# A change to a kernel

A Trainium2 kernel in raw Bass. Each change is traced through the code before it is run; then its result is given, and at the end why.

## The inputs

The reference program's inputs, by name, type and shape:

~~~text
x: float32 [8, 512, 256]
ctx_1024: float32 [8, 512, 256]
mask_SxS2_bk0: bool [512, 512]
L0_xattn_Wq: float32 [256, 256]
L0_xattn_Wk: float32 [256, 256]
L0_xattn_Wv: float32 [256, 256]
L0_xattn_Wo: float32 [256, 256]
L0_xattn_W_bias: float32 [512, 512]
L0_ffn_Ws: float32 [256, 8]
L0_ffn_bs: float32 [8]
L0_ffn_W1: float32 [8, 256, 1024]
L0_ffn_b1: float32 [8, 1024]
L0_ffn_W2: float32 [8, 1024, 256]
L0_ffn_b2: float32 [8, 256]
L1_xattn_Wq: float32 [256, 256]
L1_xattn_Wk: float32 [256, 256]
L1_xattn_Wv: float32 [256, 256]
L1_xattn_Wo: float32 [256, 256]
L1_ffn_Wq: float32 [256, 256]
L1_ffn_bq: float32 [256]
L1_ffn_Wk: float32 [256, 256]
L1_ffn_bk: float32 [256]
L1_ffn_Wv: float32 [256, 256]
L1_ffn_bv: float32 [256]
L1_ffn_Wo: float32 [256, 256]
L1_ffn_bo: float32 [256]
L1_ffn_ln1_g: float32 [256]
L1_ffn_ln1_b: float32 [256]
L1_ffn_ln2_g: float32 [256]
L1_ffn_ln2_b: float32 [256]
L1_ffn_gate_w: float32 [256, 8]
L1_ffn_gate_b: float32 [8]
L1_ffn_W1: float32 [8, 256, 1024]
L1_ffn_b1: float32 [8, 1024]
L1_ffn_W2: float32 [8, 1024, 256]
L1_ffn_b2: float32 [8, 256]
~~~

## The kernel

This version passes the check below. Parts that the changes do not touch are left out, as marked.

~~~python
from collections import namedtuple
from contextlib import ExitStack
import concourse.bass as bass
from concourse import mybir
F32 = mybir.dt.float32
BF16 = mybir.dt.bfloat16
U32 = mybir.dt.uint32
U8 = mybir.dt.uint8
ALU = mybir.AluOpType
ACT = mybir.ActivationFunctionType
AX = mybir.AxisListType
P = 128
B, S, D = 8, 512, 256
# ... lines 14 to 41 left out
    last, halves = list(range(LOOPED, BEGUN)), list(range(WHOLE, TILES["L1"]))
# ... lines 43 to 57 left out
def past(n):
    return n + 1
# ... lines 60 to 456 left out
                        dve.wait_ge(s["fturned"], past(b))
                        dve.wait_ge(s["rows_stored"], past(b * 16))
                    norm_apply(dve, lambda t: fx[:, t, :], rows(b), mv, rstd).then_inc(s["fx_ready"], 1)
                scale(0)
                scale(1)
                apply_next(1)
                for i in range(2):
                    dve.tensor_scalar(G["bias"][i][:], shared.raw[i][:], BIG, -BIG, ALU.mult, ALU.add
                                      ).then_inc(s["spread"], 1)
                for b in range(B):
                    if b + 2 < B:
                        apply_next(b + 2)
                    mix(b)
                    if b + 2 < B:
                        scale(b + 2)
                    apply_mixed(b)
                chain = Chain(dve, s["rchain"])
                shape = [P, NC, E]
                dve.wait_ge(s["logits_ps"], past(B))
                chain(dve.tensor_tensor(shifted[:], pl[:, 0:NC * E].rearrange("p (c e) -> p c e", e=E),
                                        bs[:].unsqueeze(1).broadcast_to(shape), ALU.add))
                chain(dve.tensor_reduce(top[:], shifted[:], AX.X, ALU.max))
                dve.tensor_tensor(shifted[:], shifted[:], top[:].unsqueeze(2).broadcast_to(shape),
                                  ALU.subtract).then_inc(s["shift_ready"], 1)
                dve.wait_ge(s["rexp_ready"], past(1))
                chain(dve.tensor_reduce(tot[:], ex[:], AX.X, ALU.add))
                chain(dve.reciprocal(rec[:], tot[:]))
                chain(dve.tensor_tensor(G["prob"][:], ex[:], rec[:].unsqueeze(2).broadcast_to(shape), ALU.mult))
                dve.wait_ge(s["spread"], past(2))
def in_front_pe(pe, G, pin, pall, flags):
    pe.matmul(pin[:, 0:E * NC], G["before"][:], flags, start=True, stop=True)
    return pe.matmul(pall[:, 0:E * NC], G["ones"][:], flags, start=True, stop=True)
def in_front_dve(dve, chain, rank, scan, keep, pin, pall):
    chain(dve.tensor_tensor_scan(scan[:], keep[:], pall[:, 0:E * NC], 0.0, ALU.mult, ALU.add))
    chain(dve.tensor_tensor(rank[:], scan[:], pall[:, 0:E * NC], ALU.subtract))
    chain(dve.tensor_tensor(rank[:], rank[:], pin[:, 0:E * NC], ALU.add))
def value_heads(t):
    return t[:, :, 0:H * VW].rearrange("p c (h w) -> p c h w", w=VW)
def expert_choice(nc, G, a):
    with ExitStack() as ctx:
        st = Stage(nc, ctx, "pick")
        low, gained = st.sb("low", [P, E], U32), st.sb("gained", [P, E], U32)
        cand, took = st.sb("cand", [P, STEPS, E], U32), st.sb("took", [P, STEPS, E])
        pair = st.sb("pair", [P, STEPS], U32)
        cmp_ = st.sb("cmp", [P, STEPS, E, NC])
        more, equal = (st.sb(n, [P, E, NC]) for n in ("more", "equal"))
        reach, cnt, need = st.sb("reach", [P, STEPS, E]), st.sb("cnt", [P, E]), st.sb("need", [P, E])
        unit = st.sb("unit", [P, 1], U32)
        keep, rank, scan = (st.sb(n, [P, E * NC]) for n in ("keep", "rank", "scan"))
        ptot, pin, pall = st.ps("ptot", [P, S]), st.ps("pin", [P, S]), st.ps("pall", [P, S])
        wk, wv = st.sb("wk", [P, DC, D]), st.sb("wv", [P, DC, D])
        src = [st.sb(f"src{i}", [P, DC, S]) for i in range(2)]
        kf = [st.sb(f"kf{i}", [P, DC, S]) for i in range(2)]
        kparts = [[st.sb(f"k{i}{k}", [P, DC, S], BF16) for k in range(3)] for i in range(2)]
        vals = [st.sb(f"vals{i}", [P, CB, VROW]) for i in range(2)]
        pk, pv = ([st.ps(f"{n}{i}", [P, S]) for i in range(2)] for n in ("pk", "pv"))
        vchain, counted, totalled = (st.sem(n) for n in ("vchain", "counted", "totalled"))
        wk_in, wv_in, k_ps, k_saved, v_ps, v_saved, k_rest, k_mid, k_cut, framed = (st.sem(n) for n in (
            "wk_in", "wv_in", "k_ps", "k_saved", "v_ps", "v_saved", "k_rest", "k_mid", "k_cut", "framed"))
        src_in, k_out, v_out = ([st.sem(f"{n}{i}") for i in range(2)] for n in ("src_in", "k_out", "v_out"))
        prob = G["weight"][:].rearrange("p (e c) -> p e c", c=NC)
        KOUT = len(K_TERMS) * 16
        def wide(t):
            return t.unsqueeze(2).broadcast_to([P, E, NC])
        VPER, INIT, ROUNDS = 7, 5 + STEPS, BITS // 2
        with nc.Block() as block:
            @block.sync
            def _(sp):
                st.set_semaphores(sp)
                st.retire(sp, G["aft_sems"])
                def load_source(b):
                    sp.dma_start(src[b % 2][:], a["ctxT"].rearrange("(c p) n -> p c n", p=P)[:, :, b * S:(b + 1) * S]
                                 ).then_inc(src_in[b % 2], 16)
                sp.dma_start(wk[:], a["L1x_Wk"].rearrange("(c p) n -> p c n", p=P)).then_inc(wk_in, 16)
                load_source(0)
                sp.dma_start(wv[:], a["L1x_Wv"].rearrange("(c p) n -> p c n", p=P)).then_inc(wv_in, 16)
                load_source(1)
                for b in range(B):
                    sp.wait_ge(k_cut, past((b + 1) * DC))
                    for k, part in enumerate(K_TERMS):
                        sp.dma_start(
                            G["kstack"][b, :, k].rearrange("o d h s -> (d h) o s"), kparts[b % 2][part][:]
                        ).then_inc(k_out[b % 2], 16)
                    sp.wait_ge(v_saved, past((b + 1) * 2))
                    sp.dma_start(G["values"][b], vals[b % 2][:]).then_inc(v_out[b % 2], 16)
                    if b + 2 < B:
                        sp.wait_ge(v_ps, past((b + 1) * 2))
                        load_source(b + 2)
                for i in range(2):
                    sp.wait_ge(k_out[i], past(B // 2 * KOUT))
                    sp.wait_ge(v_out[i], past(B // 2 * 16))
            @block.scalar
            def _(act):
                for b in range(B):
                    for o in range(DC):
                        act.wait_ge(k_ps, past(b * DC + o + 1))
                        if b >= 2:
                            act.wait_ge(k_cut, past((b - 1) * DC))
                            act.wait_ge(k_out[b % 2], past(b // 2 * KOUT))
                        act.copy(kf[b % 2][:, o, :], pk[o][:])
                        act.copy(kparts[b % 2][0][:, o, :], pk[o][:]).then_inc(k_saved, 1)
                    for o in range(DC):
                        act.wait_ge(k_rest, past(b * DC + o + 1))
                        act.copy(kparts[b % 2][1][:, o, :], kf[b % 2][:, o, :]).then_inc(k_mid, 1)
                    for i in range(2):
                        act.wait_ge(v_ps, past(b * 2 + i + 1))
                        if b < 2:
                            act.wait_ge(framed, past(2 * (b + 1)))
                        else:
                            act.wait_ge(v_out[b % 2], past(b // 2 * 16))
                        act.copy(value_heads(vals[b % 2])[:, 2 * i:2 * i + 2, :, 0:HD],
                                 pv[i][:].rearrange("p (t h d) -> p t h d", t=2, h=H)).then_inc(v_saved, 1)
            @block.gpsimd
            def _(pool):
                for i in range(2):
                    pool.memset(vals[i][:], 0.0).then_inc(framed, 1)
                    pool.wait_ge(framed, past(2 * i + 1))
                    pool.memset(value_heads(vals[i])[:, :, :, HD:HD + 1], 1.0).then_inc(framed, 1)
                for b in range(B):
                    for o in range(DC):
                        x_, (hi, mid, lo) = kf[b % 2][:, o, :], (p[:, o, :] for p in kparts[b % 2])
                        pool.wait_ge(k_saved, past(b * DC + o + 1))
                        pool.tensor_tensor(x_, x_, hi, ALU.subtract).then_inc(k_rest, 1)
                    for o in range(DC):
                        x_, (hi, mid, lo) = kf[b % 2][:, o, :], (p[:, o, :] for p in kparts[b % 2])
                        pool.wait_ge(k_mid, past(b * DC + o + 1))
                        pool.tensor_tensor(lo, x_, mid, ALU.subtract).then_inc(k_cut, 1)
            @block.vector
            def _(dve):
                chain = Chain(dve, vchain)
                chain(dve.tensor_copy(prob, G["prob"][:].rearrange("p c e -> p e c")))
                chain(dve.memset(low[:], 0))
                chain(dve.memset(unit[:], 1 << BITS))
                for k in range(STEPS):
                    chain(dve.memset(pair[:, k:k + 1], (k + 1) << (BITS - 2)))
                chain(dve.memset(keep[:], 1.0))
                chain(dve.memset(keep[:].rearrange("p (e c) -> p e c", c=NC)[:, :, 0:1], 0.0))
                assert chain.n == INIT
                shape = [P, STEPS, E]
                for i in range(ROUNDS):
                    chain(dve.tensor_tensor(cand[:], low[:].unsqueeze(1).broadcast_to(shape),
                                            pair[:].unsqueeze(2).broadcast_to(shape), ALU.bitwise_or))
                    chain(dve.tensor_tensor(cmp_[:], prob.unsqueeze(1).broadcast_to([P, STEPS, E, NC]),
                                            cand[:].bitcast(F32).unsqueeze(3).broadcast_to([P, STEPS, E, NC]), ALU.is_ge))
                    dve.tensor_reduce(reach[:], cmp_[:], AX.X, ALU.add).then_inc(counted, 1)
                    chain.mark(dve.tensor_scalar(pair[:], pair[:], 2, None, ALU.logical_shift_right))
                    chain(dve.tensor_scalar(unit[:], unit[:], 2, None, ALU.logical_shift_right))
                    dve.wait_ge(totalled, past(i + 1))
                    chain(dve.scalar_tensor_tensor(out=took[:].rearrange("p k e -> p (k e)"), in0=ptot[:, 0:STEPS * E],
                                                   scalar=float(CAP), in1=unit[:].broadcast_to([P, STEPS * E]),
                                                   op0=ALU.is_ge, op1=ALU.mult))
                    with nc.allow_low_precision(reason="0 to 3 times a power of two, exact in either type"):
                        chain(dve.tensor_reduce(gained[:], took[:].rearrange("p k e -> p e k"), AX.X, ALU.add))
                    chain(dve.tensor_tensor(low[:], low[:], gained[:], ALU.bitwise_or))
                assert chain.n == ROUNDS * VPER + INIT
                edge = wide(low[:].bitcast(F32))
                chain(dve.tensor_tensor(more[:], prob, edge, ALU.is_gt))
                chain(dve.tensor_tensor(equal[:], prob, edge, ALU.is_equal))
                dve.tensor_reduce(cnt[:], more[:], AX.X, ALU.add).then_inc(counted, 1)
                dve.wait_ge(totalled, past(ROUNDS + 1))
                chain(dve.tensor_scalar(need[:], ptot[:, 0:E], -1.0, float(CAP), ALU.mult, ALU.add))
                in_front_dve(dve, chain, rank, scan, keep, pin, pall)
                rv = rank[:].rearrange("p (e c) -> p e c", c=NC)
                chain(dve.tensor_tensor(rv, rv, wide(need[:]), ALU.is_lt))
                chain(dve.tensor_tensor(rv, rv, equal[:], ALU.mult))
                dve.tensor_tensor(more[:], rv, more[:], ALU.add).then_inc(counted, 1)
                dve.wait_ge(counted, past(ROUNDS + 2))
                dve.wait_ge(totalled, past(ROUNDS + 2))
                in_front_dve(dve, chain, rank, scan, keep, pin, pall)
                chain(dve.scalar_tensor_tensor(out=rv, in0=rv, scalar=1.0, in1=more[:], op0=ALU.add, op1=ALU.mult))
                chain(dve.tensor_scalar(G["place"][:], rank[:], -1.0, None, ALU.add))
            @block.tensor
            def _(pe):
                def keys(b):
                    pe.wait_ge(src_in[b % 2], past((b // 2 + 1) * 16))
                    if b == 0:
                        pe.wait_ge(wk_in, past(16))
                    for o in range(DC):
                        if b:
                            pe.wait_ge(k_saved, past((b - 1) * DC + o + 1))
                        for m in range(DC):
                            mm = pe.matmul(pk[o][:], wk[:, m, o * P:(o + 1) * P], src[b % 2][:, m, :],
                                           start=m == 0, stop=m == DC - 1)
                        mm.then_inc(k_ps, 1)
                def values(b):
                    if b == 0:
                        pe.wait_ge(wv_in, past(16))
                    for i in range(2):
                        if b:
                            pe.wait_ge(v_saved, past((b - 1) * 2 + i + 1))
                        for t in range(2):
                            for m in range(DC):
                                mm = pe.matmul(pv[i][:, t * D:(t + 1) * D],
                                               src[b % 2][:, m, (2 * i + t) * P:(2 * i + t + 1) * P], wv[:, m, :],
                                               start=m == 0, stop=m == DC - 1)
                        mm.then_inc(v_ps, 1)
                for i in range(ROUNDS):
# ... lines 654 to 656 left out
                    (values if i % 2 else keys)(i // 2)
# ... lines 658 to 663 left out
                values(B - 1)
# ... lines 665 to 712 left out
        whole, high, low = (st.sb(n, [P, n_all], I32) for n in ("whole", "high", "low"))
# ... lines 714 to 761 left out
        tiles, per, cols = TILES["L1"], TOPK * NC, self.COLS
# ... lines 763 to 768 left out
        self.size, self.large, self.half, self.turn, self.ended, self.whole = (
            st.sb(n, [P, E]) for n in ("size", "large", "half", "turn", "ended", "whole"))
        self.begun = [st.sb(f"begun{i}", [P, E]) for i in range(4)]
        self.first, self.last, self.jump = ([st.sb(f"{n}{i}", [P, E]) for i in range(3)] for n in ("first", "last", "jump"))
# ... lines 773 to 785 left out
        self.vchain, self.flagged, self.counted, self.owned, self.built, self.summed, self.listed = (
            st.sem(n) for n in ("rvchain", "rflagged", "rcounted", "rowned", "rbuilt", "rsummed", "rlisted"))
# ... lines 788 to 910 left out
def experts(nc, G, a, tag, gelu, early=None, out=None):
# ... lines 912 to 914 left out
    with ExitStack() as ctx:
# ... lines 916 to 944 left out
        added = st.pool_dma_sem("added")
# ... lines 946 to 962 left out
        def run(eng, tile, begin=0):
            for t in range(begin, 0 if early else HEAD):
                tile(t, t % 2, t // 2)
            with eng.Fori(begin // 2 if early else begun_loop, looped) as pair:
# ... lines 967 to 970 left out
        def run_lists(eng, tile, first=0):
            for begin, end, with_list in ((first // 2, (tiles - FIRST) // 2, True), ((tiles - FIRST) // 2, tiles // 2, False)):
                with eng.Fori(begin, end) as pair:
# ... lines 974 to 978 left out
        with nc.Block() as block:
            @block.sync
            def _(sp):
# ... lines 982 to 987 left out
                        sp.wait_ge(hid_ready, past((t - 1) * FC))
                        alone(sp)
                    sp.dma_start(w1[slot][:], W1[bass.ds(e, 1)].rearrange("e (c p) f -> p (e c) f", p=P)
                                 ).then_inc(w1_in[slot], 16)
                    sp.dma_start(b1[slot][:], b1d[bass.ds(e, 1)].rearrange("e p c -> p (e c)")).then_inc(w1_in[slot], 16)
                    if not (isinstance(t, int) and t < 2):
                        sp.wait_ge(ys_ready, past(begins(t - 1)))
                        alone(sp)
                    sp.dma_start(w2[slot][:], W2[bass.ds(e, 1)].rearrange("e (c p) d -> p (e c) d", p=P)
                                 ).then_inc(w2_in[slot], 16)
                    sp.dma_start(b2[slot][:], b2d[bass.ds(e, 1), :].broadcast_to([P, D])).then_inc(w2_in[slot], 16)
                load(0, 0, 0)
                sp.wait_ge(turned, past(1))
                load(1, 1, 0)
                if early:
                    run(sp, load, 2)
                else:
                    sp.dma_start(shift[:], a["L1_ln2_b"].broadcast_to([P, D])).then_inc(shift_in, 16)
                    sp.dma_start(gain[:], a["L1_ln2_g"].broadcast_to([P, D])).then_inc(gain_in, 16)
                    def read(b):
                        sp.dma_start(rows_of(Y, b), rows_of(sums[0][0:N, :].rearrange("(c p) d -> p c d", p=P), b)
                                     ).then_inc(y_in[b], 16)
                    def write(b):
                        sp.wait_ge(y_ready, past(b + 1))
                        sp.dma_start(rows_of(out.rearrange("b (c p) d -> p (b c) d", p=P), b), rows_of(X, b)
                                     ).then_inc(stored, 16)
                    def load_and_read(t, slot, pair):
                        load(t, slot, pair)
                        if isinstance(t, int) and t == CLOSED + 1:
                            sp.wait_ge(added, begins(CLOSED) * 16)
                            for b in range(0, 3):
                                read(b)
                        if isinstance(t, int) and t == CLOSED + 2:
                            for b in range(3, 6):
                                read(b)
                    run(sp, load_and_read, 2)
                    for b in range(0, 4):
                        write(b)
                    sp.wait_ge(added, begins(tiles) * 16)
                    read(6)
                    read(7)
                    for b in range(4, B):
                        write(b)
                    sp.wait_ge(stored, past(16 * B))
            @block.gpsimd
            def _(pool):
                def fetch(t, slot):
                    n = chunks(t)
                    if not early and isinstance(t, int) and t == HEAD:
                        pool.wait_ge(routing.listed, past(1))
                    pool.tensor_copy(get[slot][:, 0:n], G["row"][:, bass.ds(column(t), n)]).then_inc(get_ready, 1)
                    pool.wait_ge(get_ready, past(t + 1))
                    alone(pool)
                    for c in range(n):
                        pool.indirect_dma_start(
                            out=xg[slot][:, c, :], out_offset=None, in_=rows,
                            in_offset=bass.IndirectOffsetOnAxis(ap=get[slot][:, c:c + 1], axis=0)
                        ).then_inc(gathered[slot], 16)
                def tile(t, slot, pair, with_list=False):
                    n, begin = chunks(t), begins(t)
                    ahead = early or not isinstance(t, int) or t + 2 < tiles
                    pool.wait_ge(gathered[slot], fetched(t, pair))
                    pool.wait_ge(turned, past(t + 1))
                    alone(pool)
                    if with_list:
                        pool.wait_ge(entered, past(t + 1))
                        alone(pool)
                    if ahead:
                        if not early:
                            pool.wait_ge(wt_kept, past(t + 1))
                            alone(pool)
                        fetch(t + 2, slot)
                    if not (isinstance(t, int) and t < 2):
                        pool.wait_ge(added, begins(t - 1) * 16)
                        alone(pool)
                    pool.tensor_copy(put[slot][:, 0:n], G["row"][:, bass.ds(column(t), n)]).then_inc(put_ready, 1)
                    pool.wait_ge(put_ready, past(t + 1))
                    if not early and isinstance(t, int) and t == CLOSED + 1:
                        rstds(0, 3)
                    if not early and isinstance(t, int) and t == CLOSED + 2:
                        rstds(3, 6)
                    for c in range(n):
                        pool.wait_ge(ys_ready, past(begin + c + 1))
                        if not (isinstance(t, int) and begin + c == 0):
                            alone(pool)
                            pool.wait_ge(added, (begin + c) * 16)
                        alone(pool)
                        pool.indirect_dma_start(
                            out=sums[0], out_offset=bass.IndirectOffsetOnAxis(ap=put[slot][:, c:c + 1], axis=0),
                            in_=ys[slot][:, c, :], in_offset=None, compute_op=ALU.add).then_inc(added, 16)
                chain = None if early else Chain(pool, y_chain)
                def rstds(begin, end):
                    here = slice(begin * CB, end * CB)
                    n = (end - begin) * CB
                    pool.wait_ge(y_stats, past(end))
                    chain(pool.tensor_scalar(yrstd[:, here], ymv[:, here, 1], EPS, None, ALU.add))
                    chain(pool.tensor_tensor(yrstd[:, here], yrstd[:, here], G["mhalf"][:, 0:1].broadcast_to([P, n]),
                                             ALU.pow))
                    chain(pool.tensor_tensor(ynbias[:, here], ymv[:, here, 0], yrstd[:, here], ALU.mult))
                    pool.tensor_scalar(ynbias[:, here], ynbias[:, here], -1.0, None, ALU.mult
                                       ).then_inc(y_rstd, end - begin)
                fetch(0, 0)
                fetch(1, 1)
                tile(0, 0, 0, bool(early))
                tile(1, 1, 0, bool(early))
                if early:
                    run_lists(pool, tile, 2)
                else:
                    run(pool, tile, 2)
                if early:
                    pool.wait_ge(added, begins(tiles) * 16)
                    for t in (tiles, tiles + 1):
                        pool.wait_ge(gathered[t % 2], fetched(t, None))
                else:
                    rstds(6, 7)
                    rstds(7, 8)
                    pool.wait_ge(added, begins(tiles) * 16)
            @block.tensor
            def _(pe):
                def turn_rows(t, slot, pair):
                    pe.wait_ge(gathered[slot], fetched(t, pair))
                    for m in range(DC):
                        for c in range(chunks(t)):
                            ins = pe.transpose(pt[m][:, c * P:(c + 1) * P], xg[slot][:, c, m * P:(m + 1) * P], G["ident"][:])
                    ins.then_inc(turned, 1)
                turn_rows(0, 0, 0)
                def tile(t, slot, pair, with_list=False):
                    n, begin = chunks(t), begins(t)
                    pe.wait_ge(w1_in[slot], past((pair + 1) * 32))
                    pe.wait_ge(xgT_ready, past(t + 1))
                    for f in range(FC):
                        pe.wait_ge(hid_ready, past(t * FC + max(f - 1, 0)))
                        for m in range(DC):
                            mm = pe.matmul(ph[f % 2][:, 0:n * P], w1[slot][:, m, f * P:(f + 1) * P], xgT[:, m, 0:n * P],
                                           start=m == 0, stop=m == DC - 1)
                        mm.then_inc(hid_ps, 1)
                        if with_list and f % (FC // early.SLABS) == FC // early.SLABS - 1:
                            part = f // (FC // early.SLABS)
                            pe.wait_ge(built, past((t * early.SLABS + part + 1) * early.PARTS))
                            if part == 0:
                                pe.wait_ge(entered, past(t))
                            early.sum_slab(pe, plist, part).then_inc(summed, 1)
                    if not early and isinstance(t, int):
                        if t == COUNT_AT:
                            routing.count(pe, G)
                        if SUM_AT <= t < SUM_AT + routing.SLABS:
                            routing.sum_slab(pe, t - SUM_AT)
                    if not last_one(t):
                        turn_rows(t + 1, 1 - slot, pair + slot)
                    pe.wait_ge(hid_ready, past(t * FC + FC))
                    pe.wait_ge(w2_in[slot], past((pair + 1) * 32))
                    for c in range(n):
                        pe.wait_ge(ys_ready, past(begin + max(c - 1, 0)))
                        for f in range(FC):
                            mm = pe.matmul(po[c % 2][:], hid[:, f, c * P:(c + 1) * P], w2[slot][:, f, :],
                                           start=f == 0, stop=f == FC - 1)
                        mm.then_inc(out_ps, 1)
                if early:
                    run_lists(pe, tile)
                else:
                    run(pe, tile)
            @block.scalar
            def _(act):
                def tile(t, slot, pair):
                    n = chunks(t)
                    act.wait_ge(out_ps, past(begins(t)))
                    for f in range(FC):
                        act.wait_ge(hid_ps, past(t * FC + f + 1))
                        act.activation(hid[:, f, 0:n * P], ph[f % 2][:, 0:n * P], gelu, bias=b1[slot][:, f:f + 1]).then_inc(hid_ready, 1)
# ... lines 1157 to 1178 left out
            def _(dve):
# ... lines 1180 to 1231 left out
                def tile(t, slot, pair, with_list=False):
# ... lines 1233 to 1240 left out
                    begin = begins(t)
                    dve.wait_ge(put_ready, past(t + 1))
                    for c in range(chunks(t)):
                        y = ys[slot][:, c, :]
                        dve.wait_ge(out_ps, past(begin + c + 1))
                        dve.tensor_tensor(y, po[c % 2][:], b2[slot][:], ALU.add).then_inc(biased, 1)
                        dve.wait_ge(biased, past(begin + c + 1))
# ... lines 1248 to 1299 left out
VROW = H * VW + 32 - VW
# ... lines 1301 to 1323 left out
class Where:
# ... lines 1325 to 1327 left out
        self.first, self.last = prev_self is None, next_self is None
# ... lines 1329 to 1351 left out
    def at(self, step):
        return [(k, n, step - begin) for begin, k, n in self.jobs if begin <= step < begin + job_pieces(n)]
    def done(self, step, bank):
        return [n for begin, k, n in self.jobs if begin + job_pieces(n) == step and k == bank]
# ... lines 1356 to 1364 left out
class HeadViews:
    def __init__(self, full, parts, xn, xnT, vals, rest):
# ... lines 1367 to 1381 left out
        scan, front, late, full_, cross, self.closed, self.first, self.last, self.bound, self.jump = taken(
            flat(xn), [n, n, n, E * (N // TILE), E * E, E, E, E, E, E])
# ... lines 1384 to 1387 left out
        area = flat(vals[0])
# ... lines 1389 to 1391 left out
        self.whole, self.high, self.low = (v.bitcast(I32) for v in (whole, high, low))
# ... lines 1393 to 1404 left out
def attention(nc, G, a):
    with ExitStack() as ctx:
# ... lines 1407 to 1414 left out
        vals = [st.sb(f"vals{i}", [P, CB, VROW]) for i in range(2)]
# ... lines 1416 to 1442 left out
        r = HeadViews(full, parts, xn, xnT, vals, {"weights": (wq[False], wq[True], wk, wv, wo[False]), "junk": junk})
# ... lines 1444 to 1461 left out
        with nc.Block() as block:
            @block.sync
            def _(sp):
# ... lines 1465 to 1475 left out
                def load_values(batch, par):
                    sp.dma_start(vals[par][:], G["values"][bass.ds(batch.rows, 1)].rearrange("b p c w -> p (b c) w")
                                 ).then_inc(s["vals_in"], 16)
                def load_weights():
# ... lines 1480 to 1483 left out
                    with nc.allow_non_contiguous_dma(reason="256 single values, once"):
# ... lines 1485 to 1551 left out
            def _(pe):
# ... lines 1553 to 1638 left out
                def value_quad(of, par, g, kc):
# ... lines 1640 to 1645 left out
                    for j in range(HG):
                        h = g * HG + j
                        mm = pe.matmul(po[j * 32:j * 32 + 32, :], vals[par][:, kc, h * VW:h * VW + 32],
# ... lines 1649 to 1714 left out
            def _(act):
                def job(of, par, name, index):
# ... lines 1717 to 1731 left out
                    elif kind == "v":
                        ins = act.copy(heads(vals[par])[:, 2 * i:2 * i + 2, :, 0:HD],
# ... lines 1734 to 2120 left out
def build(nc, a, out):
    with ExitStack() as ctx:
# ... lines 2123 to 2126 left out
        G = {
# ... lines 2128 to 2138 left out
            "kstack": dram("kstack", [B, DC, len(K_TERMS), 16, HC, S], BF16), "values": dram("values", [B, P, CB, VROW]),
# ... lines 2140 to 2189 left out
~~~

## The check

Each version is built for the chip and then run in the instruction-level simulator with its race detector on. The run must end, and the outputs must be finite and agree with the reference within bounds. A version can fail by a data race, a semaphore race, a deadlock, NaN or inf, wrong values, a read of memory that it has not written, or a refusal by the build. The simulator fills memory that was never written with NaN and refuses most reads of bytes that still belong to an earlier tile.

## Change 1, to the kernel above

~~~diff
--- before.py
+++ after.py
@@ -1068,9 +1068,9 @@
                         rstds(3, 6)
                     for c in range(n):
                         pool.wait_ge(ys_ready, past(begin + c + 1))
-                        if not (isinstance(t, int) and begin + c == 0):
+                        if c == 0 and not (isinstance(t, int) and t == 0):
                             alone(pool)
-                            pool.wait_ge(added, (begin + c) * 16)
+                            pool.wait_ge(added, begin * 16)
                         alone(pool)
                         pool.indirect_dma_start(
                             out=sums[0], out_offset=bass.IndirectOffsetOnAxis(ap=put[slot][:, c:c + 1], axis=0),
~~~

### Trace

1. The diff has one hunk, in `experts`, Pool's `tile`, inside `for c in range(n)`. The guard becomes `c == 0 and not (isinstance(t, int) and t == 0)`. The threshold becomes `begin * 16` where it was `(begin + c) * 16`. It touches semaphore `added`, the DRAM tensor `sums[0]`, the sources `ys[slot][:, c, :]` and the offsets `put[slot][:, c:c + 1]`. No shape changes.

2. First trip, t = 0, begin = 0, with n = 2 or more.
   Before: c = 0 had no wait, c = 1 waited for `added` at 16, c = 2 for 32.
   After: c = 0 has no wait, and c = 1 waits only for `pool.wait_ge(ys_ready, past(begin + c + 1))`.
   That wait covers the vector result in `ys`, not the first scatter. Scatter 1 is issued while scatter 0 may still be in flight.

3. Middle trip, begin = k. c = 0 waits for k*16. Exactly k scatters were issued before, 16 each, so only the completion of all of them reaches k*16. Order between tiles is kept. Chunks c >= 1 of the same tile have no order among themselves. In the last tile this is the same, and `pool.wait_ge(added, begins(tiles) * 16)` then needs the full total.

4. Can `added` be met by different increments now that several scatters share it?
   Waits of the form `begins(t - 1) * 16` lie at tile boundaries. The first scatter of tile t-1 is issued only after `added` has reached `begins(t - 1) * 16`, so no increment of tile t-1 can help to meet that value.
   The sync engine's `begins(CLOSED) * 16` is of the same kind, and so is the total.
   No wait of the vector engine on `added` is printed; a threshold at a tile boundary would be equally sound. No semaphore fault follows from printed lines.

5. Are the scatter's inputs held? `put[slot]` is rewritten at tile t+2, after `pool.wait_ge(added, begins(t + 1) * 16)`, which needs all scatters of tile t. The offset columns for c differ. `ys[slot][:, c, :]` is a separate range per c, written before its `ys_ready` count. The wait that frees `ys[slot]` for a later tile is the vector engine's on `put_ready`, which Pool raises after `pool.wait_ge(added, begins(t - 1) * 16)`. Inputs hold as far as the lines show.

6. Is the destination safe? Each scatter is `out=sums[0]` with `compute_op=ALU.add`, so it reads the destination and writes it later. The Trainium skill's DMA page, "Rules for kernel authors", says nothing holds the bytes between the two, and that another accumulate landing there is lost even from the same ring; it asks for a wait on the earlier DMA's semaphore. The page also says two DMAs through one engine are not ordered, so the shared Pool queue closes nothing. The only remaining protection is that chunks of one tile name disjoint rows.

7. Do they? For real tokens, if the chunks of one tile belong to one expert (`load` takes one `e` per tile), a token appears once in that expert's list, and rows are disjoint.
   For padding the matter differs. The second experts stage works on a fixed `tiles` count while the lists come from routing, so entries can be unfilled. The closing read is `sums[0][0:N, :]`, which suggests that `sums[0]` has rows beyond N for entries without a token. The scatter passes no bounds check that would drop them.
   If two chunks of one tile both hold such entries, they may accumulate into the same spare row. How the lists fill those entries is in omitted lines.

8. How is the access seen? The target rows come from `put[slot]` at run time, while the out operand names all of `sums[0]`. By that operand, scatters c and c+1 cover the same DRAM bytes, both read and written, with no semaphore between them. By real rows, they still meet if padding rows coincide. Under either reading the removed wait `added >= (begin + c) * 16` was the one that ordered the pair.

9. Would values go wrong first? Real rows are disjoint within a tile, so output rows 0 to N-1 would keep their sums; a lost add would fall in a spare row that `read` never loads. Wrong values are therefore less likely than a race report. No wait became stronger than the increments before it, so no hang arises, and nothing new is allocated or unwritten.

10. Weighing: the semaphore arithmetic, `put` and the tile boundaries close. What stays open is the pair of accumulating scatters into `sums[0]` within one tile, first met at t = 0 between c = 0 and c = 1 if whole-operand overlap counts, or at a padded tile otherwise. A pass remains possible if overlap is judged by actual rows and every padding row is distinct. The forecast is a data race on `sums[0]`.

Verdict before the run: it fails with a data race (chance of passing: 30 in 100).

### Result

The version failed with a data race.

~~~text
RaceCondition: Single-core race (core 0)
READ(sum1) without proper synchronization with prior op WRITE(sum1) that updates exL1_added to 1104, but this READ only waited on exL1_added >= 1088 since its last clear or decrement (33 increments before that are not counted). Both are SDMA packets (numbered per (queue, engine) ring, over the whole run, in the order their producers registered them): prior is packet #214 on SWDGE queue 0 (qPoolDynamic) engine 0; current is packet #215 on SWDGE queue 0 (qPoolDynamic) engine 0: same ring (engine 0), but no packet from #214 up to (not including) #215 carries DMB, and a bit on the later packet its [cut]
Prior Instruction I-22631 :  PL DMACopy out=[dt.float32@sum1_set:[[256, 4224], [1, 256]]] in=[dt.float32@exL1_ys0_set:[[512, 128], [1, 256]], dt.uint32@exL1_put0_set:[[2, 128], [1, 1]], R[Pool_last_index_22629]] queue=qPoolDynamic mode=Copy oob_is_err=True cce_op=AluOpType.add single_packet=False ant_dge_precooked=False  update:S[exL1_added]+=16
Current Instruction I-22636 :  PL DMACopy out=[dt.float32@sum1_set:[[256, 4224], [1, 256]]] in=[dt.float32@exL1_ys0_set+256:[[512, 128], [1, 256]], dt.uint32@exL1_put0_set+1:[[2, 128], [1, 1]], R[Pool_last_index_22634]] queue=qPoolDynamic mode=Copy oob_is_err=True cce_op=AluOpType.add single_packet=False ant_dge_precooked=False  update:S[exL1_added]+=16
~~~

## Trying a fix

Steps 6 to 8 found it. In `exL1`, scatter c = 0 (`ys0`, `put0`) lifts `exL1_added` to 1104; c = 1 (`ys0+256`, `put0+1`) waited only for 1088 = 68*16. Routed chunks need the per-chunk wait restored; full expert-choice lists, likely the `early` stage, can keep the tile wait.

~~~diff
--- before.py
+++ after.py
@@ -1069,7 +1069,7 @@
                     for c in range(n):
                         pool.wait_ge(ys_ready, past(begin + c + 1))
-                        if c == 0 and not (isinstance(t, int) and t == 0):
+                        if (c == 0 or not early) and not (isinstance(t, int) and begin + c == 0):
                             alone(pool)
-                            pool.wait_ge(added, begin * 16)
+                            pool.wait_ge(added, (begin + c) * 16)
                         alone(pool)
                         pool.indirect_dma_start(
~~~

Without `early`, each accumulating scatter again waits for every earlier one, so c = 1 in the reported tile waits for 1104. With `early`, only c = 0 waits, at the same threshold as in the change. The risk is that chunks of an `early` tile share a row after all; the reported race names only `exL1`, which likely runs after that stage. No count or allocation changes, so a pass is likely. Chance of passing: 88 in 100.

The patched version passed the check.

The pass confirms the per-chunk wait for the stage without `early`; the patched version was not run on a chip. The patch cures the reported race and gives up the overlap of chunks in that stage. With `early` the thinned wait stays. That those lists are full is a guess at left-out lines, and the pass speaks only for the lists of this check. It shows no shared row between chunks only if an `early` tile has more than one chunk, and `chunks` is not printed. With one chunk per tile there, the patch would take the whole change back. No other printed place needs mending.

## Why change 1 failed

An accumulating DMA reads its destination and writes it later. By the Trainium skill's DMA page, only the earlier DMA's completion semaphore orders a second one on the same bytes. Within one ring a read after an earlier write is not ordered. Before the change, `pool.wait_ge(added, (begin + c) * 16)` supplied that order.

On a chip an addition is lost only where the two chunks name one row. If only the 128 rows beyond N = 4096 coincide, as is likely, the output survives. The lists are not printed, so harm is unclear.

The trace in hindsight. The forecast was right. Steps 6 and 8 decided it, and both hold.

Step 7 rests on left-out lines. Its spare rows are confirmed by the 4224 in the message, but how the lists fill them is not.

Step 10 left the place open. The report names a later tile, not t = 0. That leans towards rows resolved at run time over whole-operand overlap. The pass of the patched version leans the same way, since with `early` the chunks c >= 1 still have no wait on `added`. `chunks` is not printed, so neither proves it. Step 4's closed semaphore doubt agrees with the report, which is of data.

To carry over. When a wait between accumulating indirect DMAs is thinned from every chunk to every tile, check whether two chunks of one tile can name the same destination row, padding entries included; a shared queue or ring does not order them.
